# A change to a kernel

A Trainium2 kernel in raw Bass. Each change is traced through the code before it is run; then its result is given, and at the end why.

## The inputs

From the reference program:

~~~python
kernel_name = 'mk_adaln_d1_jaxref_r4_60af2d'
~~~

The reference program's inputs, by name, type and shape:

~~~text
L0_attn_x: float32 [4, 2048, 256]
L0_attn_Wq: float32 [256, 256]
L0_attn_Wk: float32 [256, 256]
L0_attn_Wv: float32 [256, 256]
L0_attn_Wo: float32 [256, 256]
L0_attn_bo: float32 [256]
L0_attn_proj: float32 [16, 64, 16]
L0_ffn_router_prob: float32 [4, 512, 4]
L0_ffn_norm_w: float32 [256]
L0_ffn_norm_b: float32 [256]
L0_ffn_q_w: float32 [256, 256]
L0_ffn_q_b: float32 [256]
L0_ffn_k_w: float32 [256, 256]
L0_ffn_k_b: float32 [256]
L0_ffn_v_w: float32 [256, 256]
L0_ffn_v_b: float32 [256]
L0_ffn_o_w: float32 [256, 256]
L0_ffn_o_b: float32 [256]
L0_c: float32 [4, 256]
L0_wmod: float32 [256, 1536]
~~~

## The kernel

This version passes the check below. Parts that the changes do not touch are left out, as marked.

~~~python
from contextlib import ExitStack
import concourse.bass as bass
from concourse import mybir
F32 = mybir.dt.float32
F32R = mybir.dt.float32r
ALU = mybir.AluOpType
ACT = mybir.ActivationFunctionType
AX = mybir.AxisListType
P = 128
# ... lines 10 to 15 stand in the diff
class Chain:
    def __init__(self, eng, sem):
        self.eng, self.sem, self.base, self.n, self.outer = eng, sem, 0, 0, []
    def __call__(self, ins):
        ins.then_inc(self.sem, 1)
        self.n += 1
        self.eng.wait_ge(self.sem, self.base + self.n)
    def enter(self, i, per):
        self.outer.append((self.base, self.n, per))
        self.base, self.n = self.base + self.n + i * per, 0
    def leave(self, trips):
        assert self.n == self.outer[-1][2], self.n
        self.base, n, per = self.outer.pop()
        self.n = n + per * trips
def adaln_block(nc, x, Wq, Wk, Wv, Wo, bo, proj, norm_w, norm_b, q_w, q_b, k_w, k_b, v_w, v_b, o_w, o_b,
                cond, wmod, out):
    B, T, D = x.shape
    NH, NM, DK = proj.shape
    H2N, EXPERTS = 8, 4
    DH = D // H2N
    KD = D // P
    NT, NC = T // P, T // CH
    GR = NH * NM // P
    assert NC == EXPERTS and NT == NC * TPC and KD == 2 and GR == 8
    PHI = 1.0 / NM ** 0.5
    QS = 1.0 / DK ** 0.5
# ... lines 42 to 44 left out
    slot_of = {e: s for s, e in enumerate(expert)}
# ... lines 46 to 53 left out
    STEPS = KT // 2
    MAXU = TPC * NC
    SLOTS = len(stages) * STEPS
# ... lines 57 to 68 left out
    k_scr = nc.dram_tensor("k_scr", (2, D, T), F32, kind="Internal").ap()
    q_scr = nc.dram_tensor("q_scr", (2, D, T), F32, kind="Internal").ap()
    one_scr = nc.dram_tensor("one_scr", (KS6, T), F32, kind="Internal").ap()
    with ExitStack() as ctx:
        def sb(name, shape, dt=F32, stack=ctx):
            return stack.enter_context(nc.sbuf_tensor(name, shape, dt))
        def sem(name):
            return ctx.enter_context(nc.semaphore(name))
        X = sb("X", [P, NT, D])
        W1T = sb("W1T", [P, 2, KD, 2 * D], F32R)
# ... lines 79 to 84 left out
        PB = sb("PB", [P, 2, 2, CH], F32R)
# ... lines 86 to 88 left out
        COLS = sb("COLS", [P, 4, KD])
        COLM = sb("COLM", [P, 2, 2])
        QBS = sb("QBS", [P, KD])
        ident = sb("ident", [P, P])
# ... lines 93 to 96 left out
        VE = sb("VE", [P, NT])
# ... lines 98 to 100 left out
        WN = sb("WN", [P, 8, KD, D], stack=s0)
        PN = sb("PN", [P, GR, P], stack=s0)
        WM = sb("WM", [P, KD, 6 * D], stack=s0)
        CT = sb("CT", [P, KD, B], stack=s0)
        CE = sb("CE", [P, KD, B], stack=s0)
        SC = sb("SC", [P, KD, B], stack=s0)
        SCB = sb("SCB", [P, KD, B, P], stack=s0)
        GS = sb("GS", [P, 2, 2, D], stack=s0)
        s0.close()
        s1 = ExitStack()
        QOP = sb("QOP", [97, QS6, CH], F32R, stack=s1)
        KOP = sb("KOP", [97, KS6, T], F32R, stack=s1)
        CS = sb("CS", [2 * DH, 2, CH], stack=s1)
        s1.close()
        PHIQ = sb("PHIQ", [P, GR, T])
        s2 = ExitStack()
        XH = sb("XH", [P, 2, D], stack=s2)
        HT = sb("HT", [P, KD, P], stack=s2)
        HTR = sb("HTR", [P, 2, KD, P], F32R, stack=s2)
        QK = sb("QK", [P, 2 * D], stack=s2)
        SQ = sb("SQ", [P, 2 * D], stack=s2)
        N2 = sb("N2", [P, 2, 2 * NH], stack=s2)
# ... lines 123 to 129 stand in the diff
        VE1, RSTD1 = sb("VE1", [P, 2], stack=s2), sb("RSTD1", [P, 2], stack=s2)
        s2.close()
        V2 = sb("V2", [P, KT, D])
        s4 = ExitStack()
        SUM = sb("SUM", [P, NC + 1, CH], stack=s4)
        s4.close()
        Hh = sb("Hh", [P, NT, D])
        s5 = ExitStack()
        PR = sb("PR", [P, 2, 2, 2, CH], stack=s5)
        TS0 = sb("TS0", [P, 2, 2, CH], stack=s5)
# ... lines 140 to 148 left out
        s3 = ExitStack()
        NUM = sb("NUM", [P, NC + 1, CH], stack=s3)
        s3.close()
        DENS = sb("DENS", [P, CH])
        KVS = DENS[:].rearrange("p (a j n) -> p a j n", a=2, j=2)
        NUMS = sb("NUMS", [P, 2, CH])
# ... lines 155 to 160 stand in the diff
        def out_ps(e):
            if e == 0:
                return bank(2, 2)
# ... lines 164 to 171 stand in the diff
                   one_set one_st k_one am am_rd mxt shift0 shift1 shift2 shift3 shift4 shift5
                   sc_b ex pv psum_t den2 cs_up c_out pool_own rcp at at_last base ops fin st0 st1 st2 st3 fin_n dve_own""".split()
        S = {n: sem(n) for n in names}
        q_in = [S[f"q_in{i}"] for i in range(QS6)]
        shift = [S[f"shift{i}"] for i in range(QS6)]
        block = ctx.enter_context(nc.Block())
# ... lines 178 to 181 left out
        def slot(s):
            return slice(s * TPC, (s + 1) * TPC)
# ... lines 184 to 201 left out
        def wait_all(eng, *waits):
            for s_, value in waits:
                eng.wait_ge(s_, value)
        @block.sync
        def _(sp):
            for w, src in enumerate((Wq, Wk, Wv, Wo, q_w, k_w, v_w, o_w)):
                sp.dma_start(WN[:, w], src.rearrange("(e p) d -> p e d", p=P)).then_inc(S["w_in"], 16)
            sp.dma_start(WM[:], wmod.rearrange("(k p) n -> p k n", p=P)).then_inc(S["c_in"], 16)
            for k in range(KD):
                sp.dma_start(CT[:, k], cond[:, k * P:(k + 1) * P].rearrange("b p -> p b"),
                             allow_slow_non_contiguous=True).then_inc(S["c_in"], 16)
            for dst, src in ((BO, bo), (VB, v_b), (OB, o_b)):
                sp.dma_start(dst[:], src.rearrange("(a n) -> a n", a=1).broadcast_to([P, D])).then_inc(S["vec_in"], 16)
            for n, src in enumerate((norm_w, norm_b, q_b, k_b)):
                sp.dma_start(COLS[:, n], src.rearrange("(k p) -> p k", p=P),
# ... lines 217 to 223 stand in the diff
                sp.dma_start(one_scr[i:i + 1, :].rearrange("o (p n) -> (o p) n", n=DH), ones[0:T // DH, :]
                             ).then_inc(S["one_st"], 16)
            sp.wait_ge(S["one_st"], 16 * KS6)
            def load_x(b, s):
                sp.dma_start(X[:, slot(s)], xv[:, bass.ds(b * NC + expert[s], 1)].rearrange("p o t d -> p (o t) d")
                             ).then_inc(S["x_first" if s == 0 else "x_rest"], 16)
            for s in range(NC):
                load_x(0, s)
            def load_q(b, u):
                h, c = units[u]
                for r, half in ((0, 0), (32, 1), (64, 0)):
                    sp.dma_start(QOP[r:r + DH, u % QS6].bitcast(F32),
                                 q_scr[half, h * DH:(h + 1) * DH, c * CH:(c + 1) * CH]).then_inc(q_in[u % QS6], 16)
            def batch(b, last):
                for s in range(NC):
                    e = expert[s]
                    for n, t in blocks(s):
                        dst, j = (k_scr, t) if t < 2 else (q_scr, t - 2)
                        sp.wait_ge(S["q_lo"], NQ * b + n + 1)
                        for half in range(2):
                            sp.dma_start(dst[half, j * P:(j + 1) * P, e * CH:(e + 1) * CH],
                                         QKS[:, n % 3, half].bitcast(F32)).then_inc(scr[n % 3], 16)
                    n0 = blocks(s)[0][0]
                    wait_all(sp, stored(b, n0), stored(b, n0 + 2))
                    for r, half in ((0, 0), (32, 0), (64, 1)):
                        sp.dma_start(KOP[r:r + DH, 0, e * CH:(e + 1) * CH].bitcast(F32),
                                     k_scr[half, 0:DH, e * CH:(e + 1) * CH]).then_inc(S[f"kf{e}"], 16)
# ... lines 251 to 253 left out
                def load_k(h):
                    for r, half in ((0, 0), (32, 0), (64, 1)):
                        sp.dma_start(KOP[r:r + DH, h % KS6].bitcast(F32),
                                     k_scr[half, h * DH:(h + 1) * DH, :]).then_inc(S[f"k_in{h}"], 16)
                def load_shift(u):
                    sp.wait_ge(S["mxt"], NU * b + u + 1)
                    for g in range(4):
                        dst = QOP[96:97, u % QS6, :].bitcast(F32).rearrange("o (t g n) -> o t g n", t=TPC, g=4)[:, :, g]
                        sp.dma_start(dst, MXT[32 * g:32 * g + TPC, u % 2, :]).then_inc(shift[u % QS6], 16)
# ... lines 263 to 281 left out
                for k, e in enumerate(results):
                    s = slot_of[e]
                    sp.wait_ge(S["fin"], NC * b + k + 1)
                    sp.dma_start(ov[:, bass.ds(b * NC + e, 1)].rearrange("p o t d -> p (o t) d"),
                                 X[:, slot(s)]).then_inc(st[s], 16)
# ... lines 287 to 297 left out
        def _(pool):
            g = nc.gpsimd
            g.memset(PN[:], 0.0).then_inc(S["nb0"], 1)
            g.memset(ident[:], 0.0).then_inc(S["id0"], 1)
            pool.wait_ge(S["id0"], 1)
            g.affine_select(out=ident[:], in_=ident[:], compare_op=ALU.not_equal, fill=1.0, base=0,
# ... lines 304 to 308 left out
            pool.wait_ge(S["setup_ok"], 1)
            def rsqrt_tile(b, t, par):
                wait_all(pool, (S["ve1"], b * NT + t + 1))
                g.tensor_tensor(RSTD1[:, par:par + 1], VE1[:, par:par + 1], minus_half[:, 0:1], ALU.pow
                                ).then_inc(S["rstd1"], 1)
            def low_h(b, t):
# ... lines 315 to 328 stand in the diff
                    wait_all(pool, (S[ready], n))
# ... lines 330 to 339 stand in the diff
                    src = X[:, bass.ds(t, 1)].rearrange("p t d -> p (t d)")
                    g.tensor_tensor(src, src, BOG[:], ALU.add).then_inc(S["xb"], 1)
                    if at < NT - 2:
                        low_h(b, t + 2)
                over_tiles(tile)
                for it in range(NC + 1):
                    if 1 <= it < NC:
                        s = it - 1
                        for op, m, ready, signal in ((ALU.mult, 2, "h2a", "h2m"), (ALU.add, 1, "h2m", "h2")):
                            wait_all(pool, (S[ready], (NC if ready == "h2a" else NC - 1) * b + s + 1))
                            g.tensor_tensor(Hh[:, slot(s)], Hh[:, slot(s)],
                                            MODB[:, bass.ds(b, 1), m, :].broadcast_to([P, TPC, D]), op
                                            ).then_inc(S[signal], 1)
# ... lines 353 to 359 left out
                gate = MODB[:, bass.ds(b, 1), 3, :]
                own_g(g.tensor_tensor(OWG[:], OWT[:], gate.broadcast_to([P, KD, D]), ALU.mult))
                for e in results:
                    s, m = slot_of[e], width[e]
                    own_g(g.tensor_tensor(Hh[:, slot(s), 0:m], Hh[:, slot(s), 0:m], OB[:, 0:m]
                                          .rearrange("p (o d) -> p o d", o=1).broadcast_to([P, TPC, m]), ALU.add))
                    own_g(g.tensor_tensor(Hh[:, slot(s)], Hh[:, slot(s)], gate.broadcast_to([P, TPC, D]), ALU.mult))
                    g.tensor_tensor(X[:, slot(s)], X[:, slot(s)], Hh[:, slot(s)], ALU.add).then_inc(S["base"], 1)
                own_g.leave(B)
                for k in range(SLOTS):
                    stage = stages[k // STEPS]
                    pool.wait_ge(S["ex"], exps(b, k // STEPS, k % STEPS, len(stage) - 1, 1))
                    if k >= PSUMS:
                        pool.wait_ge(S["den2"], SLOTS // 2 * b + (k - PSUMS) // 2 + 1)
                    pair = PR[:, k % 2, 0:len(stage)]
                    g.tensor_tensor(sums(k)[:, 0:len(stage)], pair[:, :, 0], pair[:, :, 1], ALU.add
                                    ).then_inc(S["psum_t"], 1)
                    for i, (z, at) in enumerate(RECIPROCALS):
                        if k == at + 1:
                            rows = min(width[z], P)
                            wait_all(pool, (S["rcp"], TPC * (len(RECIPROCALS) * b + i + 1)))
                            g.tensor_tensor(NUM[0:rows, z], NUM[0:rows, z], SUM[0:rows, z], ALU.mult
# ... lines 382 to 386 left out
        def _(act):
            a = nc.scalar
            act.wait_ge(S["c_in"], 16 * (1 + KD))
            a.activation(CE[:], CT[:], ACT.Exp, scale=-1.0).then_inc(S["sig"], 1)
            act.wait_ge(S["setup_ok"], 1)
            def modulated(b, t, at):
                n = b * NT + t
                waits = [(S["xT"], n + 1)]
                if at >= 1:
                    waits.append((S["qkv"], n))
                wait_all(act, *waits)
                for k in range(KD):
                    a.activation(HT[:, k], bank(5)[:, D + k * P:D + (k + 1) * P], ACT.Identity,
                                 bias=MODC[:, 0, k, bass.ds(b, 1)], scale=MODC[:, 1, k, bass.ds(b, 1)]
                                 ).then_inc(S["hT"], 1)
                    a.activation(HTR[:, 0, k], bank(5)[:, D + k * P:D + (k + 1) * P], ACT.Identity,
                                 bias=MODC[:, 0, k, bass.ds(b, 1)], scale=MODC[:, 1, k, bass.ds(b, 1)]
# ... lines 404 to 410 stand in the diff
            def squares(b, t, at):
# ... lines 412 to 418 stand in the diff
                if at >= 1:
                    act.wait_ge(S["xwq"], n)
# ... lines 421 to 426 stand in the diff
            def query_features(b, t, half):
                wait_all(act, (S["eqt"], 2 * (b * NT + t) + half + 1))
                a.activation(PHIQ[:, half * 4:half * 4 + 4, bass.ds(t * P, P)],
                             bank(6).rearrange("p (g n) -> p g n", g=4), ACT.Copy, bias=FAVOR_EPS * PHI,
                             scale=PHI).then_inc(S["phiq"], 1)
            def prelude(b):
# ... lines 433 to 438 left out
            def batch(b):
                def tile(t, par, at):
                    n = b * NT + t
                    if at >= 1:
                        query_features(b, t - 1, 0)
                    act.wait_ge(S["xk_sb"], n + 1)
                    a.activation(XSK[:], XSK[:], ACT.Exp).then_inc(S["expk"], 1)
                    if at < NT - 1:
                        project(b, t + 1, at + 1)
                    if at < NT - 1:
# ... lines 449 to 462 stand in the diff
                for it in range(NC + 3):
                    if it < NC:
                        g = b * NC + it
                        act.wait_ge(S["den"], g + 1)
                        if it > 0:
# ... lines 468 to 477 left out
                        for i2 in range(2):
                            half = slice(2 * i2, 2 * i2 + 2)
                            src = R[:, half].rearrange("p i j q (h o) -> p (i j q h) o", o=1)
                            a.activation(RB[:, half].rearrange("p i j (g d) -> p (i j g) d", d=DK),
                                         src.broadcast_to([P, 4 * 2 * 4, DK]), ACT.Copy).then_inc(S["rb"], 1)
                    if it >= 3:
                        for n, t in blocks(it - 3):
# ... lines 485 to 490 left out
                            if t >= 2:
                                kw = dict(bias=QBS[:, j:j + 1], scale=SCALE)
                            else:
                                kw = dict(bias=COLS[:, 3, j:j + 1])
                            a.activation(TMP[:, n % 2], bank(2 + n % 2), ACT.Identity, **kw).then_inc(S["q_tmp"], 1)
                            a.activation(QKS[:, n % 3, 0], bank(2 + n % 2), ACT.Identity, **kw).then_inc(S["q_hi"], 1)
                    if 2 <= it < NC + 2:
                        act.wait_ge(S["x2T"], b * NC + it - 1)
                        e = expert[it - 2]
                        for k in range(KD if e == 0 else 1):
                            weight, bias = ((COLM[:, e - 2, 0:1], COLM[:, e - 2, 1:2]) if e >= 2 else
                                            (COLS[:, 0, k:k + 1], COLS[:, 1, k:k + 1]))
                            a.activation(XNT[:, k], bank(k), ACT.Identity, bias=bias, scale=weight
                                         ).then_inc(S["xn_sb"], 1)
                def upper_rows(p):
                    rows = acc_rows(p)
                    act.wait_ge(S["pv"], SLOTS * b + STEPS * (p + 1))
                    if p >= 1:
                        act.wait_ge(S["fin_n"], len(stages) * b + p)
                    a.activation(CS[0:rows, 0], PS[2 * DH:2 * DH + rows, 6, :], ACT.Copy).then_inc(S["cs_up"], 1)
                    act.wait_ge(S["den2"], SLOTS // 2 * b + STEPS // 2 * (p + 1))
                    if p >= 1:
                        act.wait_ge(S["c_out"], len(stages) * b + p)
                    a.activation(CS[0:rows, 1], PS[2 * DH:2 * DH + rows, 7, :], ACT.Copy).then_inc(S["cs_up"], 1)
                for k in range(SLOTS):
                    p, n = k // STEPS, k % STEPS
                    if k >= 2:
                        act.wait_ge(S["pv"], SLOTS * b + k - 1)
                        act.wait_ge(S["psum_t"], SLOTS * b + k - 1)
                    for w in range(len(stages[p])):
                        for q in range(2):
                            act.wait_ge(S["sc_b"], exps(b, p, n, w, q))
                            a.activation(PR[:, k % 2, w, q], bank(score_bank(p, n, w, q)), ACT.Exp
# ... lines 524 to 530 left out
        def finish(dve, v, b, p, j):
            h, c = stages[p][0]
            z = NC if h >= 4 else c
            r, rows = h % 4 * DH, acc_rows(p)
            dve.wait_ge(S["cs_up"], 2 * (len(stages) * b + p) + j + 1)
            dst = (NUM, SUM)[j]
            v.tensor_tensor(dst[r:r + rows, z], PS[0:rows, 6 + j, :], CS[0:rows, j], ALU.add
                            ).then_inc(S[("fin_n", "c_out")[j]], 1)
        @block.vector
        def _(dve):
            v = nc.vector
            own = Chain(dve, S["dve_own"])
            dve.wait_ge(S["sig"], 1)
            own(v.tensor_scalar_add(CE[:], CE[:], 1.0))
            own(v.reciprocal(SC[:], CE[:]))
            own(v.tensor_tensor(SC[:], SC[:], CT[:], ALU.mult))
            for k in range(KD):
                for b in range(B):
                    v.tensor_copy(SCB[:, k, b], SC[:, k, b:b + 1].broadcast_to([P, P])).then_inc(S["sc_ok"], 1)
            dests = [(W1T, 0, QS), (W1T, 1, QS), (WvT, 0, 1.0), (WoT, 0, 1.0),
                     (W2T, 0, 1.0), (W2T, 1, 1.0), (W2T, 2, 1.0), (OWT, 0, 1.0)]
# ... lines 552 to 561 stand in the diff
            for j in range(2):
                dve.wait_ge(S["pT"], j + 1)
                own(v.tensor_copy(PB[:, 0, j], bank(j)))
                own(v.tensor_tensor(PB[:, 1, j], bank(j), PB[:, 0, j].bitcast(F32), ALU.subtract))
            dve.wait_ge(S["wT_sb"], 8)
            dve.wait_ge(S["vec_in"], 16 * 7)
            dve.wait_ge(S["mk0"], 1)
            for e in (2, 3):
                own(v.tensor_copy(COLM[0:width[e], e - 2], COLS[0:width[e], 0:2, 0]))
            own(v.tensor_scalar(QBS[:], COLS[:, 2], SCALE, None, ALU.mult))
            dve.wait_ge(S["mod"], 1)
            fm = bank(2)[:, 0:2 * KD * B].rearrange("p (m k b) -> p m k b", m=2, k=KD)
            own(v.tensor_copy(MODC[:, 0], fm[:, 0]))
            own(v.tensor_scalar(MODC[:, 1], fm[:, 1], 1.0, None, ALU.add))
            for b in range(B):
                dve.wait_ge(S["mod"], b + 2)
                own(v.tensor_copy(MODB[:, b].rearrange("p m d -> p (m d)"), bank(4 + b % 2 * 2, 2)))
                v.tensor_scalar(MODB[:, b, 2], MODB[:, b, 2], 1.0, None, ALU.add).then_inc(S["mod_sb"], 1)
                gate, t0, t1 = MODB[:, b, 0:4:3], GS[:, 0], GS[:, 1]
                own(v.tensor_scalar(t0, gate, 0.0, 2.0, ALU.is_ge, ALU.mult))
                own(v.tensor_scalar(t0, t0, -1.0, None, ALU.add))
                own(v.scalar_tensor_tensor(t1, gate, -1.0, gate, ALU.mult, ALU.max))
                own(v.scalar_tensor_tensor(gate, t1, FLOOR, t0, ALU.max, ALU.mult))
            dve.wait_ge(S["mod_sb"], B)
            v.tensor_copy(VE[:, 0:1], QBS[:, 0:1]).then_inc(S["setup_ok"], 1)
            dve.wait_ge(S["setup_ok"], 1)
            def statistics(tiles, srcs, signal):
                for t, src in zip(tiles, srcs):
                    v.bn_stats(STAT[:, t], src).then_inc(S["dve_own"], 1)
                    own.n += 1
                wait_all(dve, (S["dve_own"], own.base + own.n))
                for t in tiles:
                    v.bn_aggr(MV[:, t], STAT[:, t]).then_inc(S["dve_own"], 1)
                    own.n += 1
                dve.wait_ge(S["dve_own"], own.base + own.n)
                sl = slice(tiles[0], tiles[-1] + 1)
                v.tensor_scalar(VE[:, sl], MV[:, sl, 1], NORM_EPS, None, ALU.add).then_inc(S[signal], 1)
            def centred(dst, src, t):
# ... lines 600 to 657 stand in the diff
                dve.wait_ge(S["kvT"], b + 1)
                kvt = bank(6).rearrange("p (a g n) -> p a g n", a=2, g=GR)
                for half, r in ((0, slice(0, NM)), (1, slice(NM, P))):
                    cols = slice(half * DK, (half + 1) * DK)
                    v.tensor_copy(NW[r, :, cols], kvt[r, 0, :, cols]).then_inc(S["kw_ok"], 1)
                    for j in range(2):
                        c = 2 * j + half
                        v.tensor_copy(DW[r, 4 * j:4 * j + 4, c:c + 1], kvt[r, 1, 4 * j:4 * j + 4, 0:1]
                                      ).then_inc(S["kw_ok"], 1)
                own(v.memset(MXN[:], 0.0))
                def maxima(p0, p1):
                    for p in range(p0, min(p1, NU * MAXU)):
                        u, i, kc = stream[p]
                        dve.wait_ge(S["am"], NU * MAXU * b + p + 1)
                        v.tensor_reduce(MXP[:, u % 2, i, kc:kc + 1], bank(max_bank(p)), AX.X, ALU.max
                                        ).then_inc(S["am_rd"], 1)
                        if p == last_of[u]:
                            dve.wait_ge(S["am_rd"], NU * MAXU * b + p + 1)
                            own(v.tensor_reduce(MXN[:, u % 2, 0:TPC], MXP[:, u % 2], AX.X, ALU.max, negate=True))
# ... lines 677 to 680 left out
                for it in range(NC + 3):
                    g = b * NC + it
                    if it < NC:
# ... lines 684 to 686 left out
                        for j in range(2):
                            v_ins = v.tensor_scalar(R[:, :, j], bank(7).rearrange("p (i q n) -> p i q n", i=TPC, q=4)
                                                    [:, :, :, 2 * j:2 * j + 2], FAVOR_EPS, None, ALU.add)
                            own(v_ins)
                        v.reciprocal(R[:], R[:]).then_inc(S["rec"], 1)
                    if 1 <= it <= NC:
                        dve.wait_ge(S["rstd2"], g)
                        for i in range(TPC):
                            t = (it - 1) * TPC + i
                            v_ins = centred(Hh[:, t], X[:, t], t)
                            if i < TPC - 1:
                                own(v_ins)
                        v_ins.then_inc(S["h2a"], 1)
                    if it < NC:
                        if it > 0:
                            dve.wait_ge(S["yps"], 2 * g)
                        for i2 in range(2):
                            half = slice(i2 * 2 * P, (i2 + 1) * 2 * P)
# ... lines 705 to 716 left out
                    if it >= 3:
                        for n, t in blocks(it - 3):
                            dve.wait_ge(S["q_hi"], NQ * b + n + 1)
                            v.tensor_tensor(QKS[:, n % 3, 1], TMP[:, n % 2], QKS[:, n % 3, 0].bitcast(F32),
                                            ALU.subtract).then_inc(S["q_lo"], 1)
# ... lines 722 to 735 left out
                    if it < NC:
                        if it == 0:
                            dve.wait_ge(S["xb"], NT * (b + 1))
                        for i2 in range(2):
                            dve.wait_ge(S["yps"], 2 * g + i2 + 1)
                            half = slice(it * TPC + 2 * i2, it * TPC + 2 * i2 + 2)
                            v.tensor_tensor(X[:, half], bank(6 + i2).rearrange("p (t d) -> p t d", t=2), X[:, half],
                                            ALU.add).then_inc(S["x1"], 1)
                        dve.wait_ge(S["x1"], 2 * (g + 1))
                        statistics(range(it * TPC, (it + 1) * TPC), [X[:, it * TPC + i] for i in range(TPC)], "ve2")
# ... lines 746 to 750 left out
                dve.wait_ge(S["base"], NC * (b + 1))
                for k in range(SLOTS):
# ... lines 753 to 768 left out
                    for i, e in enumerate(results[:-1]):
# ... lines 770 to 774 left out
            def result(b, k):
                e = results[k]
                s, m = slot_of[e], width[e]
                src = out_ps(e).rearrange("p (t d) -> p t d", t=TPC)
                dve.wait_ge(S["ops"], b * NC + k + 1)
                dve.wait_ge(S["base"], b * NC + k + 1)
                v.tensor_tensor(X[:, slot(s), 0:m], src, X[:, slot(s), 0:m], ALU.add).then_inc(S["fin"], 1)
            def begin(b):
                dve.wait_ge(S["x_first"], 16 * (b + 1))
# ... lines 784 to 797 stand in the diff
                dve.wait_ge(S["fin_n"], len(stages) * (b + 1))
                for q in range(TPC):
                    own(divide_part(NC, q))
# ... lines 801 to 816 stand in the diff
                tail(b, b + 1 if b < B - 1 else None)
        @block.tensor
        def _(pe):
            mm, tr = nc.tensor.matmul, nc.tensor.transpose
            pe.wait_ge(S["id_ok"], 1)
            pe.wait_ge(S["w_in"], 16 * 8)
            for w in range(8):
                for k in range(KD):
                    for e in range(KD):
                        last = tr(bank(w)[:, k * D + e * P:k * D + (e + 1) * P], WN[:, w, e, k * P:(k + 1) * P], ident[:])
                last.then_inc(S["wT"], 1)
            pe.wait_ge(S["pj_in"], 16 * NH)
# ... lines 829 to 835 stand in the diff
            pe.wait_ge(S["wT_sb"], 3)
            for m in range(2):
                for e in range(KD):
                    o = (m * KD + e) * B
                    for k in range(KD):
                        last = mm(bank(2)[:, o:o + B], WM[:, k, m * D + e * P:m * D + (e + 1) * P], SC[:, k],
                                  start=k == 0, stop=k == KD - 1)
            last.then_inc(S["mod"], 1)
            for b in range(B):
                pe.wait_ge(S["wT_sb"], 8)
                if b >= 2:
                    pe.wait_ge(S["mod_sb"], b - 1)
                for q in range(2):
                    for k in range(KD):
                        last = mm(bank(4 + b % 2 * 2 + q), SCB[:, k, b], WM[:, k, (q + 1) * CH:(q + 2) * CH],
# ... lines 851 to 853 left out
            def x_transposes(b, t, par, at):
                n = b * NT + t
                pe.wait_ge(S["xh"], n + 1)
                if at >= 1:
                    pe.wait_ge(S["v_sb"], n)
                for k in range(KD):
                    last = tr(bank(5)[:, D + k * P:D + (k + 1) * P], XH[:, par, k * P:(k + 1) * P], ident[:])
                last.then_inc(S["xT"], 1)
            def project(b, t, at):
                n = b * NT + t
                pe.wait_ge(S["hT_lo"], n + 1)
                if at >= 1:
# ... lines 866 to 873 stand in the diff
                last.then_inc(S["qkv"], 1)
# ... lines 875 to 881 stand in the diff
            def query_features(b, t, half, at):
                n = b * NT + t
                if half == 0:
                    pe.wait_ge(S["expq"], n + 1)
                    if at >= 1:
                        pe.wait_ge(S["phiq"], 2 * n)
# ... lines 888 to 902 stand in the diff
                for a_ in range(2):
                    for j in range(2):
                        for q in range(4):
                            gr = 4 * j + q
                            W = V1[:, par, gr * 2 * DK:(gr + 1) * 2 * DK] if a_ == 0 else ones[:]
                            last = mm(bank(7)[32 * q:32 * q + 32, (2 * a_ + j) * P:(2 * a_ + j + 1) * P], W,
                                      PK[:, par, gr * P:(gr + 1) * P], start=at == 0 and a_ == 0 and j == 0,
                                      stop=at == NT - 1, skip_group_check=True, tile_position=(0, 32 * q))
                last.then_inc(S["kv"], 1)
            def batch(b, following):
# ... lines 913 to 928 stand in the diff
                over_tiles(tile)
                query_features(b, NT - 1, 0, NT - 1)
                query_features(b, NT - 1, 1, NT - 1)
                pe.wait_ge(S["kv_sb"], b + 1)
                pe.wait_ge(S["phiq"], 2 * NT * (b + 1))
                for a_ in range(2):
                    for j in range(2):
                        last = tr(bank(6)[:, (2 * a_ + j) * P:(2 * a_ + j + 1) * P], KVS[:, a_, j], ident[:])
                last.then_inc(S["kvT"], 1)
                pe.wait_ge(S["kw_ok"], 6 * (b + 1))
                pe.wait_ge(S["xq_sb"], NT * (b + 1))
                pe.wait_ge(S["v_sb"], NT * (b + 1))
                def maxima(p0, p1):
                    for p in range(p0, min(p1, NU * MAXU)):
# ... lines 943 to 955 left out
                        mm(bank(max_bank(p)), QOP[0:96, u % QS6, i * P:(i + 1) * P],
                           KOP[0:96, h % KS6, kc * CH:(kc + 1) * CH], start=True, stop=True
                           ).then_inc(S["am"], 1)
                for it in range(NC + 3):
                    g = b * NC + it
                    if it < NC:
                        cols = slice(it * CH, (it + 1) * CH)
                        if it > 0:
                            pe.wait_ge(S["x1"], 2 * g - 1)
                        for j in range(2):
                            for q in range(4):
                                last = mm(bank(6)[32 * q:32 * q + 32, :], DW[:, 4 * j + q], PHIQ[:, 4 * j + q, cols],
                                          start=j == 0, stop=j == 1, tile_position=(0, 32 * q))
                        last.then_inc(S["den"], 1)
                        for j in range(2):
                            if it > 0 and j == 0:
                                pe.wait_ge(S["mt"], 2 * g)
                            for q in range(4):
                                last = mm(bank(4 + j)[32 * q:32 * q + 32, :], NW[:, 4 * j + q],
                                          PHIQ[:, 4 * j + q, cols], start=True, stop=True,
                                          tile_position=(0, 32 * q))
# ... lines 977 to 1013 left out
                    if it < NC:
                        pe.wait_ge(S["gated"], 2 * (b + 1))
# ... lines 1016 to 1035 left out
                def output(k):
# ... lines 1037 to 1039 left out
                    rows = min(m, P)
# ... lines 1041 to 1060 left out
                def values(k):
# ... lines 1062 to 1070 left out
                    last.then_inc(S["pv"], 1)
                def denominators(m):
                    p, n = 2 * m // STEPS, 2 * m % STEPS
                    pe.wait_ge(S["psum_t"], SLOTS * b + 2 * m + 2)
# ... lines 1075 to 1142 left out
~~~

## The check

Each version is built for the chip and then run in the instruction-level simulator with its race detector on. The run must end, and the outputs must be finite and agree with the reference within bounds. A version can fail by a data race, a semaphore race, a deadlock, NaN or inf, wrong values, a read of memory that it has not written, or a refusal by the build. The simulator fills memory that was never written with NaN and refuses most reads of bytes that still belong to an earlier tile.

## Change 1, to the kernel above

~~~diff
--- before.py
+++ after.py
@@ -10,6 +10,7 @@
 CH = 512
 TPC = CH // P
 PARTS = ((0, 0), (0, 1), (1, 0))
+HP = P // 2
 FAVOR_EPS = 1e-6
 NORM_EPS = 1e-5
 FLOOR = 0.25
@@ -123,7 +124,6 @@
         QKT = sb("QKT", [P, 2, 4, P], F32R, stack=s2)
         MXK, MXQ = sb("MXK", [P, NH], stack=s2), sb("MXQ", [P, NH], stack=s2)
         XSK = sb("XSK", [P, NH * NM], stack=s2)
-        XSQ = sb("XSQ", [P, NH * NM], stack=s2)
         PK = sb("PK", [P, 2, NH * NM], stack=s2)
         V1 = sb("V1", [P, 2, D], stack=s2)
         STAT1, MV1 = sb("STAT1", [P, 2, 6], stack=s2), sb("MV1", [P, 2, 2], stack=s2)
@@ -155,6 +155,7 @@
         R = sb("R", [P, TPC, 2, 4, 2])
         RB = sb("RB", [P, TPC, 2, P])
         MT = sb("MT", [P, 2, CH])
+        XSQ = sb("XSQ", [P, 2, NH * NM])
         PS = ctx.enter_context(nc.psum_tensor("PS", [P, 8, CH], F32))
         def bank(i, n=1):
             return PS[:, i:i + n, :].rearrange("p b n -> p (b n)")
@@ -164,8 +165,8 @@
             return bank(0) if e == 1 else bank(1)[:, (0 if e == 2 else 4 * width[2]):][:, 0:TPC * width[e]]
         names = """w_in c_in vec_in pj_in id0 id_ok nb0 mh_ok mk0
                    wT wT_sb pT pT_sb sig sc_ok mod mod_sb setup_ok
-                   x_first x_rest ve1 rstd1 xh xT hT hT_hi hT_lo qkv qk_sb sq v_sb n2 qkT qkT_sb qkT_lo xwk xwq xk_sb xq_sb expk expq
-                   phik kv kv_sb eqt kvT phiq gated xb kw_ok
+                   x_first x_rest ve1 rstd1 xh xT hT hT_hi hT_lo qk qkv qk_sb sq v_sb n2 qkT qkT_sb qkT_lo xwk xwq xk_sb xq_sb expk expq
+                   phik kv n2_half kv_sb eqt kvT phiq gated xb kw_ok
                    den den_sb num num_sb denT rec rb rT mt yps x1
                    ve2 rstd2 ve3 rstd3 h2a h2m h2 x2 x2T xn_sb qp q_tmp q_hi q_lo scr0 scr1 scr2 vp v2_sb init_ok
                    q_in0 q_in1 q_in2 q_in3 q_in4 q_in5 kf0 kf1 kf2 kf3 k_in1 k_in2 k_in3 k_in4 k_in5 k_in6 k_in7
@@ -217,7 +218,7 @@
                              allow_slow_non_contiguous=True).then_inc(S["vec_in"], 16)
             sp.wait_ge(S["nb0"], 1)
             for h in range(NH):
-                r, c = h % 2 * NM, h % 8 * DK
+                r, c = h % 2 * NM, (h // 8 * 4 + h % 4) * DK
                 sp.dma_start(PN[r:r + NM, h // 2, c:c + DK], proj[h]).then_inc(S["pj_in"], 16)
             sp.wait_ge(S["one_set"], 1)
             for i in range(KS6):
@@ -315,14 +316,36 @@
                 n = b * NT + t
                 wait_all(pool, (S["hT"], KD * (n + 1)), (S["hT_hi"], KD * (n + 1)))
                 g.tensor_tensor(HTR[:, 1], HT[:], HTR[:, 0].bitcast(F32), ALU.subtract).then_inc(S["hT_lo"], 1)
+            def first_norm(b, t, par, at):
+                n = b * NT + t
+                if at >= 2:
+                    wait_all(pool, (S["xT"], n - 1))
+                if at == 0 and b > 0:
+                    wait_all(pool, (S["pv"], SLOTS * b))
+                wait_all(pool, (S["rstd1"], n + 1))
+                g.tensor_scalar(XH[:, par], X[:, t], MV1[:, par, 0:1], RSTD1[:, par:par + 1], ALU.subtract, ALU.mult
+                                ).then_inc(S["xh"], 1)
+            def norms(b, t, par):
+                wait_all(pool, (S["sq"], b * NT + t + 1))
+                sq = SQ[:].rearrange("p (h d) -> p h d", d=DK)
+                for i, w in enumerate((8, 4, 2)):
+                    g.tensor_tensor(sq[:, :, 0:w], sq[:, :, 0:w], sq[:, :, w:2 * w], ALU.add).then_inc(S["n2_half"], 1)
+                    pool.wait_ge(S["n2_half"], 3 * (b * NT + t) + i + 1)
+                order = dict(j=2, h=NH // 4)
+                even, odd = (sq[:, :, i].rearrange("p (j a h) -> p j a h", **order) for i in range(2))
+                g.tensor_tensor(N2[:, par].rearrange("p (a j h) -> p j a h", **order), even, odd, ALU.add
+                                ).then_inc(S["n2"], 1)
             def prelude(b):
                 rsqrt_tile(b, 0, 0)
+                first_norm(b, 0, 0, 0)
+                rsqrt_tile(b, 1, 1)
+                first_norm(b, 1, 1, 1)
+                rsqrt_tile(b, 2, 0)
                 gate = MODB[:, bass.ds(b, 1), 0, :]
                 g.tensor_tensor(WoG[:], WoT[:], gate.broadcast_to([P, KD, D]), ALU.mult).then_inc(S["gated"], 1)
                 g.tensor_tensor(BOG[:], BO[:], gate.rearrange("p o d -> p (o d)"), ALU.mult).then_inc(S["gated"], 1)
-                rsqrt_tile(b, 1, 1)
-                rsqrt_tile(b, 2, 0)
                 low_h(b, 0)
+                norms(b, 0, 0)
                 low_h(b, 1)
             def batch(b):
                 def rsqrt(cols, ready, signal, n):
@@ -330,10 +353,14 @@
                     g.tensor_tensor(RSTD[:, cols], VE[:, cols], minus_half[:, cols], ALU.pow).then_inc(S[signal], 1)
                 def tile(t, par, at):
                     n = b * NT + t
+                    if at < NT - 2:
+                        first_norm(b, t + 2, par, at + 2)
                     if at >= 2:
                         wait_all(pool, (S["kv"], n - 1))
                     wait_all(pool, (S["expk"], n + 1))
                     g.tensor_scalar(PK[:, par], XSK[:], FAVOR_EPS, PHI, ALU.add, ALU.mult).then_inc(S["phik"], 1)
+                    if at < NT - 1:
+                        norms(b, t + 1, 1 - par)
                     if at < NT - 3:
                         rsqrt_tile(b, t + 3, 1 - par)
                     wait_all(pool, (S["xh"], n + 1), (S["gated"], 2 * (b + 1)))
@@ -404,7 +431,7 @@
                                  ).then_inc(S["hT_hi"], 1)
             def project(b, t, at):
                 n = b * NT + t
-                act.wait_ge(S["qkv"], n + 1)
+                act.wait_ge(S["qk"], n + 1)
                 if at >= 1:
                     act.wait_ge(S["qkT"], n)
                 a.activation(QK[:], bank(4), ACT.Copy).then_inc(S["qk_sb"], 1)
@@ -412,7 +439,8 @@
                 n = b * NT + t
                 if at >= 1:
                     act.wait_ge(S["n2"], n)
-                a.activation(SQ[:], bank(4), ACT.Square).then_inc(S["sq"], 1)
+                act.wait_ge(S["qk_sb"], n + 1)
+                a.activation(SQ[:], QK[:], ACT.Square).then_inc(S["sq"], 1)
             def transposed(b, t, at):
                 n = b * NT + t
                 act.wait_ge(S["qkT"], n + 1)
@@ -421,6 +449,7 @@
                 a.activation(QKT[:, 0].rearrange("p a n -> p (a n)"), bank(4), ACT.Copy).then_inc(S["qkT_sb"], 1)
             def values_out(b, t, par, at):
                 n = b * NT + t
+                act.wait_ge(S["qkv"], n + 1)
                 if at >= 2:
                     act.wait_ge(S["kv"], n - 1)
                 a.activation(V1[:, par], bank(5)[:, 0:D], ACT.Copy).then_inc(S["v_sb"], 1)
@@ -449,14 +478,14 @@
                         squares(b, t + 1, at + 1)
                     if at < NT - 1:
                         values_out(b, t + 1, 1 - par, at + 1)
+                    if at < NT - 1:
+                        transposed(b, t + 1, at + 1)
                     if at >= 1:
                         query_features(b, t - 1, 1)
-                    if at < NT - 1:
-                        transposed(b, t + 1, at + 1)
                     if at < NT - 2:
                         modulated(b, t + 2, at + 2)
                     act.wait_ge(S["xq_sb"], n + 1)
-                    a.activation(XSQ[:], XSQ[:], ACT.Exp).then_inc(S["expq"], 1)
+                    a.activation(XSQ[:, par], XSQ[:, par], ACT.Exp).then_inc(S["expq"], 1)
                 over_tiles(tile)
                 query_features(b, NT - 1, 0)
                 query_features(b, NT - 1, 1)
@@ -552,10 +581,19 @@
             for w, (dst, o, s) in enumerate(dests):
                 dve.wait_ge(S["wT"], w + 1)
                 if w < 2:
-                    cols, src = slice(o * D, (o + 1) * D), bank(w).rearrange("p (k n) -> p k n", k=KD)
-                    own(v.tensor_scalar(dst[:, 0, :, cols], src, s, None, ALU.mult))
-                    v.scalar_tensor_tensor(dst[:, 1, :, cols], src, s, dst[:, 0, :, cols].bitcast(F32), ALU.mult,
-                                           ALU.subtract).then_inc(S["wT_sb"], 1)
+                    src = bank(w).rearrange("p (k n) -> p k n", k=KD)
+                    for k in range(KD):
+                        hi, lo = (dst[:, m_, k].rearrange("p (j x r d) -> p x j r d", j=2, x=2, r=2)[:, o]
+                                  for m_ in range(2))
+                        sk = src[:, k].rearrange("p (r j d) -> p j r d", r=2, j=2)
+                        for j in range(2):
+                            own(v.tensor_scalar(hi[:, j], sk[:, j], s, None, ALU.mult))
+                            low = v.scalar_tensor_tensor(lo[:, j], sk[:, j], s, hi[:, j].bitcast(F32), ALU.mult,
+                                                         ALU.subtract)
+                            if (k, j) == (KD - 1, 1):
+                                low.then_inc(S["wT_sb"], 1)
+                            else:
+                                own(low)
                     continue
                 v.tensor_scalar(dst[:, :, o * D:(o + 1) * D], bank(w).rearrange("p (k n) -> p k n", k=KD), s, None,
                                 ALU.mult).then_inc(S["wT_sb"], 1)
@@ -600,58 +638,67 @@
                 return v.tensor_scalar(dst, src, MV[:, t, 0:1], RSTD[:, t:t + 1], ALU.subtract, ALU.mult)
             own(v.memset(NW[:], 0.0))
             own(v.memset(DW[:], 0.0))
-            def first_statistics(b, t, par):
-                v.bn_stats(STAT1[:, par], X[:, bass.ds(t, 1)].rearrange("p t d -> p (t d)")
-                           ).then_inc(S["dve_own"], 1)
+            def mark(ins):
+                ins.then_inc(S["dve_own"], 1)
                 own.n += 1
-                wait_all(dve, (S["dve_own"], own.base + own.n))
-                own(v.bn_aggr(MV1[:, par], STAT1[:, par]))
+                return own.base + own.n
+            def stats_of(b, t, par):
+                if t >= 2:
+                    dve.wait_ge(S["xh"], b * NT + t - 1)
+                return mark(v.bn_stats(STAT1[:, par], X[:, t]))
+            def aggregate(par, counted):
+                dve.wait_ge(S["dve_own"], counted)
+                return mark(v.bn_aggr(MV1[:, par], STAT1[:, par]))
+            def variance(par, counted):
+                dve.wait_ge(S["dve_own"], counted)
                 v.tensor_scalar(VE1[:, par:par + 1], MV1[:, par, 1:2], NORM_EPS, None, ALU.add
                                 ).then_inc(S["ve1"], 1)
-            def first_norm(b, t, par, at):
-                n = b * NT + t
-                wait_all(dve, (S["rstd1"], n + 1))
-                if at >= 2:
-                    dve.wait_ge(S["xT"], n - 1)
-                v.tensor_scalar(XH[:, par], X[:, bass.ds(t, 1)].rearrange("p t d -> p (t d)"), MV1[:, par, 0:1],
-                                RSTD1[:, par:par + 1], ALU.subtract, ALU.mult).then_inc(S["xh"], 1)
+            def first_statistics(b, t, par):
+                variance(par, aggregate(par, stats_of(b, t, par)))
             def low_qk(b, t):
                 n = b * NT + t
                 dve.wait_ge(S["qkT_sb"], n + 1)
                 v.tensor_tensor(QKT[:, 1].rearrange("p a n -> p (a n)"), bank(4),
                                 QKT[:, 0].bitcast(F32).rearrange("p a n -> p (a n)"), ALU.subtract
                                 ).then_inc(S["qkT_lo"], 1)
-            def norms(b, t, par):
-                dve.wait_ge(S["sq"], b * NT + t + 1)
-                v.tensor_reduce(N2[:, par], SQ[:].rearrange("p (h d) -> p h d", d=DK), AX.X, ALU.add
-                                ).then_inc(S["n2"], 1)
-            def shifted(b, n, at, src, mx, dst, n2, ready, read_by, read_count, signal, between=None):
+            def heads(ap):
+                return ap.rearrange("p (h m) -> p h m", m=NM)
+            def largest(src, mx, ready, n):
                 dve.wait_ge(ready, n + 1)
-                sc = src.rearrange("p (h m) -> p h m", m=NM)
-                own(v.tensor_reduce(mx[:], sc, AX.X, ALU.max))
+                return mark(v.tensor_reduce(mx[:], heads(src), AX.X, ALU.max))
+            def with_norm(mx, n2, n, counted):
                 dve.wait_ge(S["n2"], n + 1)
-                own(v.scalar_tensor_tensor(mx[:], n2, 0.5, mx[:], ALU.mult, ALU.add))
-                if between is not None:
-                    between()
-                if at >= 1:
-                    dve.wait_ge(read_by, read_count)
-                v.tensor_tensor(dst[:].rearrange("p (h m) -> p h m", m=NM), sc,
+                dve.wait_ge(S["dve_own"], counted)
+                return mark(v.scalar_tensor_tensor(mx[:], n2, 0.5, mx[:], ALU.mult, ALU.add))
+            def shifted(src, mx, dst, counted, signal):
+                dve.wait_ge(S["dve_own"], counted)
+                v.tensor_tensor(heads(dst), heads(src),
                                 mx[:].rearrange("p (h o) -> p h o", o=1).broadcast_to([P, NH, NM]),
                                 ALU.subtract).then_inc(signal, 1)
             def batch(b):
                 def tile(t, par, at):
                     n = b * NT + t
-                    shifted(b, n, at, bank(0, 2), MXK, XSK, N2[:, par, NH:], S["xwk"], S["phik"], n, S["xk_sb"])
-                    if at < NT - 2:
-                        first_norm(b, t + 2, par, at + 2)
+                    more = at < NT - 3
+                    k1 = largest(bank(0, 2), MXK, S["xwk"], n)
                     if at == 1:
                         dve.wait_ge(S["x_rest"], 16 * (NC - 1) * (b + 1))
-                    if at < NT - 3:
-                        first_statistics(b, t + 3, 1 - par)
-                    shifted(b, n, at, bank(2, 2), MXQ, XSQ, N2[:, par, :NH], S["xwq"], S["eqt"], 2 * n, S["xq_sb"],
-                            (lambda: low_qk(b, t + 1)) if at < NT - 1 else None)
+                    if more:
+                        s1 = stats_of(b, t + 3, 1 - par)
+                    k2 = with_norm(MXK, N2[:, par, NH:], n, k1)
+                    if at >= 1:
+                        dve.wait_ge(S["phik"], n)
+                    shifted(bank(0, 2), MXK, XSK[:], k2, S["xk_sb"])
+                    if more:
+                        s2 = aggregate(1 - par, s1)
+                    q1 = largest(bank(2, 2), MXQ, S["xwq"], n)
+                    if more:
+                        variance(1 - par, s2)
                     if at < NT - 1:
-                        norms(b, t + 1, 1 - par)
+                        low_qk(b, t + 1)
+                    q2 = with_norm(MXQ, N2[:, par, :NH], n, q1)
+                    if at >= 1:
+                        dve.wait_ge(S["eqt"], 2 * (n - 1))
+                    shifted(bank(2, 2), MXQ, XSQ[:, par], q2, S["xq_sb"])
                 over_tiles(tile)
                 dve.wait_ge(S["kv"], NT * (b + 1))
                 v.tensor_copy(DENS[:], bank(7)).then_inc(S["kv_sb"], 1)
@@ -784,14 +831,12 @@
                 first_statistics(b, 0, 0)
                 first_statistics(b, 1, 1)
             def begun(b):
-                norms(b, 0, 0)
                 low_qk(b, 0)
             def tail(b, following):
                 if following is not None:
                     begin(following)
                 finish(dve, v, b, len(stages) - 1, 0)
                 if following is not None:
-                    first_norm(following, 0, 0, 0)
                     first_statistics(following, 2, 0)
                 finish(dve, v, b, len(stages) - 1, 1)
                 dve.wait_ge(S["c_out"], len(stages) * (b + 1))
@@ -801,16 +846,12 @@
                     part = slice(q * P, (q + 1) * P)
                     v.tensor_tensor(NUM[:, NC, part], NUM[:, NC, part], SUM[:, NC, part], ALU.mult
                                     ).then_inc(S["at_last"], 1)
-                    if q == 1 and following is not None:
-                        first_norm(following, 1, 1, 1)
                 result(b, NC - 1)
                 wait_all(dve, (S["fin"], NC * (b + 1)))
                 if following is not None:
                     begun(following)
             begin(0)
-            first_norm(0, 0, 0, 0)
             first_statistics(0, 2, 0)
-            first_norm(0, 1, 1, 1)
             begun(0)
             for b in range(B):
                 batch(b)
@@ -829,7 +870,7 @@
             for j in range(2):
                 pe.wait_ge(S["wT_sb"], j + 1)
                 for q in range(4):
-                    last = tr(bank(j)[:, q * P:(q + 1) * P], PN[:, 4 * j + q], ident[:])
+                    last = tr(bank(j)[:, q * P:(q + 1) * P], PN[:, q // 2 * 4 + 2 * j + q % 2], ident[:])
                 last.then_inc(S["pT"], 1)
             pe.wait_ge(S["c_in"], 16 * (1 + KD))
             pe.wait_ge(S["sc_ok"], KD * B)
@@ -866,8 +907,9 @@
                     pe.wait_ge(S["qkT_lo"], n)
                 for m, (x_, w_) in enumerate(PARTS):
                     for k in range(KD):
-                        mm(bank(4), HTR[:, x_, k], W1T[:, w_, k], start=m == 0 and k == 0,
+                        last = mm(bank(4), HTR[:, x_, k], W1T[:, w_, k], start=m == 0 and k == 0,
                            stop=m == len(PARTS) - 1 and k == KD - 1)
+                last.then_inc(S["qk"], 1)
                 pe.wait_ge(S["hT"], KD * (n + 1))
                 for k in range(KD):
                     last = mm(bank(5)[:, 0:D], HT[:, k], WvT[:, k], start=k == 0, stop=k == KD - 1)
@@ -875,7 +917,6 @@
             def qk_transposes(b, t, at):
                 n = b * NT + t
                 pe.wait_ge(S["qk_sb"], n + 1)
-                pe.wait_ge(S["sq"], n + 1)
                 for q in range(4):
                     last = tr(bank(4)[:, q * P:(q + 1) * P], QK[:, q * P:(q + 1) * P], ident[:])
                 last.then_inc(S["qkT"], 1)
@@ -888,15 +929,18 @@
                 else:
                     pe.wait_ge(S["phiq"], 2 * n + 1)
                 for q in range(4):
-                    last = tr(bank(6)[:, q * P:(q + 1) * P], XSQ[:, (half * 4 + q) * P:(half * 4 + q + 1) * P], ident[:])
+                    last = tr(bank(6)[:, q * P:(q + 1) * P], XSQ[:, t % 2, (half * 4 + q) * P:(half * 4 + q + 1) * P], ident[:])
                 last.then_inc(S["eqt"], 1)
             def feature_scores(n, at, base, o, ready, free):
                 if at >= 1:
                     pe.wait_ge(S[free], n)
                 for j in range(2):
                     for m, (x_, w_) in enumerate(PARTS):
-                        last = mm(bank(base + j), QKT[:, x_, o + j], PB[:, w_, j], start=m == 0,
-                                  stop=m == len(PARTS) - 1)
+                        for r in range(2):
+                            rows = slice(HP * r, HP * r + HP)
+                            last = mm(bank(base + r)[:, 2 * P * j:2 * P * (j + 1)], QKT[rows, x_, 2 * j + o],
+                                      PB[rows, w_, j, 2 * P * r:2 * P * (r + 1)], start=m == 0,
+                                      stop=m == len(PARTS) - 1, tile_position=(HP * r, 0))
                 last.then_inc(S[ready], 1)
             def key_values(n, par, at):
                 pe.wait_ge(S["phik"], n + 1)
@@ -913,16 +957,15 @@
                 def tile(t, par, at):
                     n = b * NT + t
                     pe.wait_ge(S["qkT_lo"], n + 1)
-                    feature_scores(n, at, 0, 2, "xwk", "xk_sb")
+                    feature_scores(n, at, 0, 1, "xwk", "xk_sb")
+                    feature_scores(n, at, 2, 0, "xwq", "xq_sb")
                     if at >= 1:
                         query_features(b, t - 1, 0, at - 1)
                     if at < NT - 1:
                         project(b, t + 1, at + 1)
-                    feature_scores(n, at, 2, 0, "xwq", "xq_sb")
+                        qk_transposes(b, t + 1, at + 1)
                     if at >= 1:
                         query_features(b, t - 1, 1, at - 1)
-                    if at < NT - 1:
-                        qk_transposes(b, t + 1, at + 1)
                     if at < NT - 2:
                         x_transposes(b, t + 2, par, at + 2)
                     key_values(n, par, at)
~~~

### Trace

1. The diff in order.
- HP=64 is added.
- XSQ leaves stack s2 and becomes a permanent [P,2,NH*NM] after MT.
- Semaphores qk and n2_half are added.
- The PN column becomes (h//8*4+h%4)*DK.
- Pool gains first_norm and norms (XH, SQ, N2), with calls in prelude and tile.
- ACT: project waits qk, squares reads QK, values_out waits qkv, `transposed` precedes the second query half, and XSQ is indexed by par.
- DVE: W1T column order changes, marks replace some chained waits, tile is reordered, and first_norm and norms leave begun and tail.
- PE: PN groups are permuted, qk is signalled, the sq wait goes, XSQ is indexed by t%2, and scores use 64-row tiles into banks base+r.

2. Sizes. NT=16, NH=16, NM=64, DK=16, D=256. Is the head order still right? `sk` splits D into (r j d), so block 2j+x, row half r, holds heads 8r+4j+0..3. PN puts head h at column (h//8*4+h%4)*16 = 64r+16(h%4). The group `q // 2 * 4 + 2 * j + q % 2` gives 4r+2j+{0,1}, which are the head pairs of 8r+4j+0..3. The score lands in bank base+r, columns 256j onward, which is head order in `bank(base,2)`. Keys are x=1 and are called with o=1; queries use o=0. The mapping is consistent.

3. N2 order: the 32 sums stand as (j a h) with a=(x r) of 4. They are stored as (a j h), index 16x+8r+4j+h, so `N2[:, par, :NH]` holds queries and `NH:` holds keys. The halving by 8, 4, 2 and then elements 0+1 sums all 16; each step waits n2_half 3n+i+1. The values agree.

4. Row tiling: could two row tiles collide in a bank? Tile r writes only bank base+r. The Trainium skill's PSUM page says that different row tiles may not access one bank at once; these use different banks. In one bank, j=0 finishes its three matmuls before j=1 starts with `start=m == 0`; clearing bits leaves j=0's data alone. The increment is on the last matmul, and the TensorE page states that matmuls complete in program order.

5. W1T setup: each hi is chained by own, and each low but the last is chained too; the last increments wT_sb. `scalar_tensor_tensor` reads one PSUM and one SBUF input, which is legal. wT_sb still gets one count per w.

6. XSQ reuse. At tile n, DVE waits eqt 2*(n-1), the count after both halves of tile n-2, the previous user of that slot. At n=1 it waits 0; at n=15 it waits 28. ACT's Exp waits xq_sb n+1, and PE waits expq. `t % 2` equals par if over_tiles unrolls t; that helper is left out. Batch change: 2*(16b-1) is needed only for slot 0, and at=0 follows the earlier batch's kvT, after all transposes. Ordered.

7. XH on Pool. Tile t+2 waits xT n+1, the transposes of t. For at=0, b>0, XH sits at bytes 0..2047 of s2, over V2; `pv` SLOTS*b ends V2's reads. X is loaded before ve1, hence before rstd1. stats_of(t+3) waits xh n+2, so MV1 and STAT1 of tile t+1 have been consumed; VE1 was read by the rsqrt before it. RSTD1 is rewritten by Pool only after ve1, which DVE raises behind the xh of the tile that read it.

8. SQ and N2: squares waits n2 n, raised after Pool's last read. N2[1-par] is written in Pool tile t after expk n+1, which follows xk_sb n+1 and so DVE's tile t-1 work. Bank 4 no longer feeds squares, so dropping PE's sq wait leaves only the QK copy, covered by qk_sb. QK's overwrite waits qkT n and follows squares through sq, n2 and xk_sb.

9. Deadlock, middle tile t. PE issues scores k and q (needing xk_sb n, xq_sb n), eqt half 0, project(t+1) (hT_lo from Pool tile t-1), transposes (qk_sb), half 1 (phiq). ACT goes phiq, expk, QK, squares, V1, transposed, phiq, modulated. DVE needs n2 n+1, produced in Pool tile t-1; its low_qk needs qkT_sb from `transposed`, which waits xwq n+1, already issued. Pool needs expk, then sq. At t=0 DVE's stats of tile 3 need xh 2, from prelude. In tail, statistics of tile 2 need xh of following tile 0, which needs only earlier ve1 and pv. No cycle.

10. Semaphore race: k1 and s1 are both DVE increments on dve_own; ACT and VectorE are strict FIFO by the TensorE page, so a wait for k1 counts in issue order. No other engine raises it.

11. Layout shift: with XSQ gone, s2 offsets are XH 0, HT 2048, HTR 3072, QK 5120, SQ 7168, N2 9216, QKT 9472, MXK/MXQ 13568, XSK 13696, PK 17792, V1 25984, STAT1 28032. With KT=16 (suggested by MAXU), V2 ends at 16384, SUM spans 16384..26623, Hh 16384..32767. STAT1, MV1 and VE1 lie past SUM, so the early tail statistics do not touch it. V1[:,0] at 25984 now overlaps the end of SUM[:,NC] (24576..26623); it formerly began at 30080.

12. Can ACT's values_out of following tile 0 write there while tail still multiplies NUM by SUM? ACT waits qkv, so it is enough if PE issues project(following,0) after the last output, which needs at_last. Those PE lines are left out; the printed lines do not show the order either way. PK and XSK are written after the DVE tail.

13. Space: the permanent part grows by 8 KiB, and s2 shrinks inside Hh's range. The full total cannot be formed.

14. Weighing: values, banks, counts and waits close. The riskiest new access is V1 over SUM's last block, possible but not shown; the riskiest shown one is Pool's XH write over V2, closed by `wait_all(pool, (S["pv"], SLOTS * b))`. A pass is expected, with a data race as the alternative.

Verdict before the run: it passes the check (chance of passing: 63 in 100).

### Result

The version passed the check. It also gave the right result on a Trainium2 chip.

## Why change 1 passed

A near version failed with a data race:

~~~text
RaceCondition: Single-core race (core 0)
READ(COLS) without proper synchronization with prior op WRITE(COLS) that updates vec_in to 64, but this READ only waited on vec_in >= 0. The prior op is SDMA packets on HWDGE queue of SP (qSPDynamicHW) engines 0,1,2,3,4,5,6,7,8,9,10,11,12,13,14,15 (#14 on engine 0).
Prior Instruction I-66 :  SP DMACopy out=[dt.float32@COLS_set:[[8, 128], [1, 2], [1, 1]]] in=[dt.float32@in_L0_ffn_norm_w_dram_set:[[1, 128], [128, 2], [1, 1]]] queue=qSPDynamicHW mode=Copy oob_is_err=True cce_op=AluOpType.bypass single_packet=False ant_dge_precooked=True  update:S[vec_in]+=16
[cut]
~~~

From that version to this one:

~~~diff
--- before.py
+++ after.py
@@ -589,7 +589,10 @@
                         for j in range(2):
                             own(v.tensor_scalar(hi[:, j], sk[:, j], s, None, ALU.mult))
-                            own(v.scalar_tensor_tensor(lo[:, j], sk[:, j], s, hi[:, j].bitcast(F32), ALU.mult,
-                                                       ALU.subtract))
-                    v.tensor_copy(VE[:, 0:1], COLS[:, 0, 0:1]).then_inc(S["wT_sb"], 1)
+                            low = v.scalar_tensor_tensor(lo[:, j], sk[:, j], s, hi[:, j].bitcast(F32), ALU.mult,
+                                                         ALU.subtract)
+                            if (k, j) == (KD - 1, 1):
+                                low.then_inc(S["wT_sb"], 1)
+                            else:
+                                own(low)
                     continue
                 v.tensor_scalar(dst[:, :, o * D:(o + 1) * D], bank(w).rearrange("p (k n) -> p k n", k=KD), s, None,
~~~

The W1T setup now writes its slices in eight instructions per `w`, yet PE must see a single `wT_sb` count when all are done. Every `hi` and every `low` but the last goes through `own`, whose `wait_ge` holds DVE until that instruction has completed. The last one carries the signal itself: `if (k, j) == (KD - 1, 1): low.then_inc(S["wT_sb"], 1)`. So the count follows all the writes and no extra operand is read.

The near version chained every `low` and signalled from a further instruction, `v.tensor_copy(VE[:, 0:1], COLS[:, 0, 0:1])`. That read of COLS stands before DVE's only printed wait for its load, `dve.wait_ge(S["vec_in"], 16 * 7)`. The message fits exactly: the three vector loads (BO, VB, OB) bring `vec_in` to 48, and the first COLS load, `norm_w`, brings it to 64, while the read had waited for 0. That load fills `COLS[:, 0]`, the column copied. The message as shown does not name the reader, but the copy is the only read of COLS in the near version that the passing version lacks.

The rule comes from the message and agrees with the Trainium skill's DMA page: landed data is known only from the full semaphore count. The wrong value would reach only VE, so harm on a chip looks unlikely (not run).

The trace in hindsight. The forecast was right. Step 5 decided the near version's point: the last `low` carries `wT_sb`, the others are chained. It did not ask what a separate signalling instruction would read.

Step 9 is false in "needs only earlier ve1 and pv": `first_norm` also waits `rstd1`, and on Pool's queue it stands behind the SLOTS loop's waits on `ex`, `den2` and `rcp`. The tail still ended.

Steps 11 and 12 rest on a guessed KT and left-out PE lines. Step 6 rests on the left-out `over_tiles`. Step 10 uses the queue's FIFO order and assumes that no left-out line raises `dve_own`. The pass settles the V1 doubt of step 12 and the space doubt of step 13 for the simulator and build; the chip result was also right.

To carry over. When one instruction that signalled a semaphore is split into several, check that the signal rides on the last real write. If a dummy instruction carries it instead, check that its source has been waited for at that point.
